# A change to a kernel

A Trainium2 kernel in raw Bass. Each change is traced through the code before it is run; then its result is given, and at the end why.

## The inputs

The reference program's inputs, by name, type and shape:

~~~text
L0_attn_a_x: float32 [4, 1024, 128]
L0_attn_a_w_in: float32 [128, 128]
L0_attn_a_w_x: float32 [128, 96]
L0_attn_a_w_dt: float32 [64, 128]
L0_attn_a_b_dt: float32 [128]
L0_attn_a_A_log: float32 [128, 16]
L0_attn_a_Dp: float32 [128]
L0_attn_b_w_in: float32 [128, 384]
L0_attn_b_b_in: float32 [384]
L0_attn_b_w_conv: float32 [384, 1, 3]
L0_attn_b_b_conv: float32 [384]
L0_attn_b_w1: float32 [3, 64]
L0_attn_b_b1: float32 [64]
L0_attn_b_w2: float32 [64, 64]
L0_attn_b_b2: float32 [64]
L0_attn_b_w3: float32 [64, 128]
L0_attn_b_filt_bias: float32 [128]
L0_attn_b_w_out: float32 [128, 128]
L0_attn_b_b_out: float32 [128]
L0_ffn_Wr: float32 [128, 8]
L0_ffn_br: float32 [8]
L0_ffn_W1: float32 [8, 128, 128]
L0_ffn_b1: float32 [8, 128]
L0_ffn_W2: float32 [8, 128, 128]
L0_ffn_b2: float32 [8, 128]
~~~

## The kernel

This version passes the check below. Parts that the changes do not touch are left out, as marked.

~~~python
from contextlib import ExitStack
import numpy as np
import concourse.bass as bass
from concourse import mybir
F32 = mybir.dt.float32
BF16 = mybir.dt.bfloat16
I32 = mybir.dt.int32
ALU = mybir.AluOpType
ACT = mybir.ActivationFunctionType
AX = mybir.AxisListType.X
P = 128
BATCH, SEQ, D = 4, 1024, 128
TOKENS = BATCH * SEQ
TILES = TOKENS // P
BT = SEQ // P
HALF = SEQ // 2
HT = HALF // P
STATES = 16
RANK = 64
GROUP = P // STATES
GROUPS = D // GROUP
PARTS = 3
QUARTER = 32
QG = QUARTER // GROUP
EXPERTS = 8
# ... lines 26 to 28 left out
DT_MIN, DT_MAX = 0.001, 0.1
EPS = 1e-5
WIDE = D + 1
ZEROED = 16 * (3 * BATCH + 1)
C_ID, C_FLIP, C_TRI = 0, P, 2 * P
C_SEL = 3 * P
C_RED = C_SEL + QG * P
# ... lines 36 to 46 left out
        for part in range(PARTS):
# ... lines 48 to 56 left out
class Plan:
# ... lines 58 to 63 left out
    def sb(self, name, shape, dt=F32):
        return self.memory.enter_context(self.nc.sbuf_tensor(name, shape, dt))
    def dma_sem(self, name):
        return self.ctx.enter_context(self.nc.semaphore(name))
    def sem(self, owner, name):
        s = self.dma_sem(name)
        self.owned[owner].append(s)
        return s
    def sems(self, owner, names):
        return [self.sem(owner, n) for n in names.split()]
    def on(self, engine):
        return self.stages[engine].append
    def run(self):
        with self.nc.Block() as block:
            for name in self.ENGINES:
                def program(eng, name=name):
                    for s in self.owned[name]:
                        eng.sem_inc(s, CREDIT)
# ... lines 82 to 85 left out
def need(eng, sem, count):
    eng.wait_ge(sem, count + CREDIT)
def alone(plan, eng, name):
    eng.sem_inc(plan.passed[name], 1)
def bank(ps, i, n=1):
    return ps[:, i * HALF:(i + n) * HALF]
def build(nc, t):
    with ExitStack() as ctx:
        ps = ctx.enter_context(nc.psum_tensor("ps", [P, 8 * HALF], F32))
        plan = Plan(nc, ctx, ctx)
        m = {"x": plan.sb("x", [P, TOKENS]),
             "const": plan.sb("const", [P, C_END]),
             "tri": plan.sb("tri", [P, P], BF16), "ones": plan.sb("ones", [P, P], BF16),
             "neg_half": plan.sb("neg_half", [P, TILES]),
             "stats": plan.sb("stats", [P, BT, 6]), "moments": plan.sb("moments", [P, BT, 2]),
             "spread": plan.sb("spread", [P, 3, TILES]), "neg_mean": plan.sb("neg_mean", [P, 3, TILES]),
             "rstd": plan.sb("rstd", [P, 3, TILES]), "shift": plan.sb("shift", [P, 3, TILES]),
             "slots": [nc.dram_tensor(f"slots{i}", (2 * TOKENS, WIDE), F32).ap() for i in range(2)],
             "answers": nc.dram_tensor("answers", (2 * TOKENS, D), F32).ap(),
             "steps": nc.dram_tensor("steps", (P, BATCH * PARTS * SEQ), BF16).ap(),
             "taps": nc.dram_tensor("taps", (1, 4 * P), F32).ap()}
# ... lines 107 to 114 stand in the diff
        mixtures_and_conv(plan2, ps, m, t)
        plan2.run()
def project(plan, ps, m, t):
    x, const = m["x"], m["const"]
# ... lines 119 to 125 stand in the diff
    w_in_t = sb("w_in_t", [P, D])
    w_low = sb("w_low", [RANK, D])
    w_z = sb("w_z", [P, D])
    w_b, w_c = sb("w_b", [P, P]), sb("w_c", [P, P])
    stats, moments = sb("in_stats", [P, 2, HT, 6]), sb("in_moments", [P, 2, HT, 2])
# ... lines 131 to 173 stand in the diff
        act.copy(w_low[:, :], ps[0:RANK, HALF:HALF + D])
        act.copy(w_b[:, :], ps[:, 2 * HALF:2 * HALF + P])
# ... lines 176 to 206 stand in the diff
            for i in range(HT):
                dve.bn_aggr(moments[:, q, i, :], stats[:, q, i, :])
            dve.drain()
            dve.tensor_scalar(spread[:, q, :], moments[:, q, :, 1], EPS, None, ALU.add).then_inc(moments_done, 1)
        def normalize(b, q):
            need(dve, rstd_done, b * 2 + (q + 1))
            need(dve, xt_psum, b * 2 + q - 1)
            for i in range(HT):
# ... lines 215 to 241 stand in the diff
        rep = lambda a: a.rearrange("p (n o) -> p n o", o=1).broadcast_to([P, STATES, GROUP])
        pe.matmul(ps[0:RANK, HALF:HALF + D], w_x[:, 0:RANK], w_in_t[:, :], start=True, stop=True)
        pe.matmul(ps[:, 2 * HALF:2 * HALF + P], w_in_t[:, :], rep(w_x[:, RANK:RANK + STATES]), start=True, stop=True)
        pe.matmul(ps[:, 3 * HALF:3 * HALF + P], w_in_t[:, :], rep(w_x[:, RANK + STATES:]), start=True,
                  stop=True).then_inc(fold_psum, 1)
        need(pe, fold_done, 2)
        pe.matmul(ps[:, 4 * HALF:4 * HALF + D], w_low[:, :], w_dt[:, :], start=True, stop=True).then_inc(fold_psum, 1)
        need(pe, fold_done, 3)
        def transpose(b, q):
            need(pe, xn_ready, b * 2 + (q + 1))
            need(pe, xt_ready, b * 2 + q - 1)
            for i in range(HT):
                last = pe.transpose(ps[:, q * HALF + i * P:q * HALF + (i + 1) * P], xn[:, q, i * D:(i + 1) * D], ident)
            last.then_inc(xt_psum, 1)
        def products(b, q):
            need(pe, xt_ready, b * 2 + (q + 1))
            for w, at, full, taken in ((w_z, 2, z_psum, z_taken), (w_in, 3, u_psum, u_taken),
# ... lines 259 to 362 stand in the diff
LAG = 7
LAST_SUM = (GROUPS - 1 + LAG) % GROUPS
def before(u, same):
    j = u - 1
    while not same(j % GROUPS):
        j -= 1
    return j
def upto(u, on_dve):
    mine = [v for v in range(GROUPS) if (v in ON_DVE) == on_dve]
    return (u // GROUPS) * len(mine) + sum(1 for v in mine if v <= u % GROUPS)
def scan(plan, ps, m, t):
    x, const, u_all = m["x"], m["const"], m["u"]
    inp, c_rows, sel, red, stack = m["inp"], m["c_rows"], m["sel"], m["red"], m["stack"]
# ... lines 376 to 383 stand in the diff
    prod_pool = plan.sem("gpsimd", "prod_pool")
    n_dve, n_pool = len(ON_DVE), GROUPS - len(ON_DVE)
    group = lambda u: QG * (u % QUARTERS) + u // QUARTERS
    slot = lambda u: bank(ps, 2 * SLOTS[u], 2)
# ... lines 388 to 396 stand in the diff
            need(pe, scanned, b * GROUPS + before(u, lambda v: SLOTS[v] == SLOTS[u]) + 1)
            g = group(u)
            for q in range(2):
                last = pe.matmul(bank(ps, 2 * SLOTS[u] + q), sel[0:PARTS * QUARTER, (g % QG) * P:(g % QG + 1) * P],
                                 stack[:, g // QG, bass.ds(b * SEQ + q * HALF, HALF)], start=True, stop=True)
            last.then_inc(dt_psum, 1)
        def state_sum(b, r):
            need_products(pe, b, QUARTERS * r + QUARTERS - 1)
            if r == 0:
                need(pe, x_added, b)
            for q in range(2):
                for c in range(QUARTERS):
                    last = pe.matmul(ps[c * QUARTER:(c + 1) * QUARTER, (6 + q) * HALF:(7 + q) * HALF],
                                     red[:, r * QUARTER:(r + 1) * QUARTER],
                                     h[:, (QUARTERS * r + c) * SEQ + q * HALF:(QUARTERS * r + c) * SEQ + (q + 1) * HALF],
                                     start=r == 0, stop=r == QG - 1)
            last.then_inc(summed, 1)
        def back_to_tokens(b):
            need(pe, y_taken, b + 1)
            for i in range(BT):
                last = pe.transpose(ps[:, 6 * HALF + i * P:6 * HALF + (i + 1) * P], y_t[:, i * P:(i + 1) * P], ident)
            last.then_inc(y_psum, 1)
# ... lines 419 to 426 left out
        for b in range(BATCH):
            pe.wait_ge(m["stacked"][b], 16 * PARTS)
# ... lines 429 to 437 left out
    def _(act):
        act.activation(warm[:, :], m["bias_p"][:, 0:1], ACT.Exp)
        with act.Fori(0, BATCH) as b:
            for u in range(GROUPS):
                need(act, dt_psum, b * GROUPS + (u + 1))
                act.activation(slot(u), slot(u), ACT.Exp, scale=m["scale_p"][:, group(u):group(u) + 1],
                               bias=m["bias_p"][:, group(u):group(u) + 1]).then_inc(decay_ready, 1)
    def multiply(eng, done, b, u):
# ... lines 446 to 448 left out
        eng.tensor_tensor(h[:, u * SEQ:(u + 1) * SEQ], h[:, u * SEQ:(u + 1) * SEQ], c_rows[:, bass.ds(b * SEQ, SEQ)],
                          ALU.mult).then_inc(done, 1)
    @plan.on("vector")
    def _(dve):
# ... lines 453 to 457 left out
        def add_to_x(b):
            need(dve, y_psum, b + 1)
            cols = bass.ds(b * SEQ, SEQ)
# ... lines 461 to 481 left out
    def _(pool):
        with pool.Fori(0, BATCH) as b:
            for u in range(GROUPS):
                if u not in ON_DVE:
                    multiply(pool, prod_pool, b, u)
def late_memory(plan, m, t):
    sb = plan.sb
    for name, shape, dt in (
            ("w_r", [P, EXPERTS], F32), ("b_r", [P, EXPERTS], F32), ("b1", [P, EXPERTS], F32), ("b2", [P, EXPERTS * D], F32),
            ("rx", [P, 2, SEQ], F32), ("rx_t", [P, 2, SEQ], F32), ("gated", [P, 2, BT, WIDE], F32), ("back", [P, BATCH, SEQ], F32),
            ("logit", [P, BT, EXPERTS], F32), ("top", [P, BT], F32), ("below", [P, 2, BT, EXPERTS], F32),
            ("prob", [P, 2, BT, EXPERTS], F32), ("ranked", [P, BT, EXPERTS], F32), ("first", [P, 2, BT], F32),
            ("onehot", [P, 2, BT, EXPERTS], BF16), ("own", [P, EXPERTS], F32), ("prior", [P, 2, EXPERTS], BF16),
# ... lines 495 to 502 left out
    def _(sp):
        for dst, src in ((m["w_r"], t["f_Wr"]), (m["b_r"], t["f_br"].rearrange("(o e) -> o e", o=1).broadcast_to([P, EXPERTS])),
                         (m["b1"], t["f_b1_t"]),
                         (m["b2"], t["f_b2"].rearrange("(o e) d -> o (e d)", o=1).broadcast_to([P, EXPERTS * D]))):
            sp.dma_start(dst[:, :], src).then_inc(m["router_in"], 16)
def statistics(dve, m, use, b):
    tiles = bass.ds(b * BT, BT) if not isinstance(b, int) else slice(b * BT, (b + 1) * BT)
    for i in range(BT):
        dve.bn_stats(m["stats"][:, i, :], m["x"][:, bass.ds(b * SEQ + i * D, D)])
    dve.drain()
    for i in range(BT):
        dve.bn_aggr(m["moments"][:, i, :], m["stats"][:, i, :])
    dve.drain()
    dve.tensor_scalar(m["spread"][:, use, tiles], m["moments"][:, :, 1], EPS, None, ALU.add)
    return dve.tensor_scalar(m["neg_mean"][:, use, tiles], m["moments"][:, :, 0], -1.0, None, ALU.mult)
def deviations(pool, m, use, first, rows, chained, count):
    tiles = slice(first * BT, (first + rows) * BT)
    pool.tensor_tensor(m["rstd"][:, use, tiles], m["spread"][:, use, tiles], m["neg_half"][:, 0:rows * BT],
                       ALU.pow).then_inc(chained, 1)
    need(pool, chained, count)
    return pool.tensor_tensor(m["shift"][:, use, tiles], m["neg_mean"][:, use, tiles], m["rstd"][:, use, tiles], ALU.mult)
class Router:
    TRANSPOSED, LOGITS, COUNTS = 0, 6, 7
    def __init__(self, plan, ps, m, tr):
        self.plan, self.ps, self.m, self.tr = plan, ps, m, tr
        self.moments = plan.sem("vector", "r_moments")
        self.rstd = plan.sem("gpsimd", "r_rstd")
# ... lines 530 to 536 left out
    def normalize(self, dve, n):
        m, use = self.m, 0 if n < BATCH else 2
        need(dve, self.rstd, 1 if n < BATCH else n - BATCH + 2)
        need(dve, self.tr.full, self.tr.at("r", n - 2))
        need(dve, self.gated, (n - 1) * BT)
        for i in range(BT):
            tile = n % BATCH * BT + i
            dve.tensor_scalar(m["rx"][:, n % 2, i * D:(i + 1) * D], m["x"][:, tile * D:(tile + 1) * D],
                              m["rstd"][:, use, tile:tile + 1], m["shift"][:, use, tile:tile + 1],
                              ALU.mult, ALU.add).then_inc(self.normal, 1)
    def transpose(self, pe, n):
        self.tr.transpose(pe, "r", n, self.m["rx"][:, n % 2, :], self.normal, n * BT + 1)
    def copy(self, act, n):
        need(act, self.logit_psum, n - 1)
        self.tr.copy(act, "r", n, self.m["rx_t"][:, n % 2, :])
# ... lines 552 to 558 left out
    def choose(self, dve, n):
        m, q = self.m, n % 2
        wide = lambda a: a.rearrange("p (i o) -> p i o", o=1).broadcast_to([P, BT, EXPERTS])
# ... lines 562 to 584 left out
            dve.tensor_tensor(m["prior"][:, 1 - q, :], m["prior"][:, q, :], m["own"][:, :], ALU.add)
    def probabilities(self, act, n):
        need(act, self.below, n + 1)
        need(act, self.placed, n - 1)
        act.activation(self.m["prob"][:, n % 2, :, :], self.m["below"][:, n % 2, :, :], ACT.Exp).then_inc(self.exp, 1)
# ... lines 590 to 600 left out
    def place(self, dve, n):
# ... lines 602 to 605 left out
        dve.drain()
# ... lines 607 to 611 left out
        dve.drain()
        dve.tensor_reduce(m["pos"][:, :], m["cum"][:, :, :], AX, ALU.add)
        dve.drain()
# ... lines 615 to 617 left out
        dve.drain()
# ... lines 619 to 621 left out
        dve.drain()
        dve.scalar_tensor_tensor(out=m["offset"][:, :], in0=m["row"][:, :], scalar=float(EXPERTS * CAP), in1=token,
                                 op0=ALU.add, op1=ALU.subtract)
        dve.drain()
        dve.tensor_tensor(m["offset"][:, :], m["offset"][:, :], m["kept"][:, :], ALU.mult)
        dve.drain()
# ... lines 628 to 630 left out
        dve.tensor_tensor(m["put"][:, q, :], m["offset"][:, :], token, ALU.add).then_inc(self.placed, 1)
    def gate_rows(self, act, n):
        m, q = self.m, n % 2
        need(act, self.gate, n + 1)
        if n >= 2:
            act.wait_ge(*self.scattered(n - 2))
        for i in range(BT):
            act.activation(m["gated"][:, q, i, 0:D], m["rx"][:, q, i * D:(i + 1) * D], ACT.Copy,
                           scale=m["gate"][:, q, i:i + 1]).then_inc(self.gated, 1)
    def scatter(self, pool, n):
        m, q = self.m, n % 2
        need(pool, self.placed, n + 1)
        if n == 0:
            pool.wait_ge(m["zeroed"], ZEROED)
        for i in range(BT):
            need(pool, self.gated, n * BT + i + 1)
            pool.indirect_dma_start(out=m["slots"][n // BATCH], out_offset=bass.IndirectOffsetOnAxis(m["put"][:, q, i:i + 1], 0),
                                    in_=m["gated"][:, q, i, :], in_offset=None).then_inc(self.put_done[n % BATCH], 16)
class Transposer:
    def __init__(self, plan, ps, m, order):
        self.ps, self.m, self.order = ps, m, order
        self.full, self.left = plan.sem("tensor", "tr_full"), plan.sem("scalar", "tr_left")
    def at(self, who, n):
        return 2 * (self.order.index((who, n)) + 1) if n >= 0 else 0
    def transpose(self, pe, who, n, src, ready, first):
        at = self.at(who, n)
        for i in range(BT):
            if i % HT == 0:
                need(pe, self.left, at - 3 + i // HT)
            need(pe, ready, first + (i if who != "v" else 0))
            last = pe.transpose(self.ps[:, i * P:(i + 1) * P], src[:, i * D:(i + 1) * D], self.m["const"][:, C_ID:C_ID + P])
            if i % HT == HT - 1:
                last.then_inc(self.full, 1)
    def copy(self, act, who, n, dst):
        at = self.at(who, n)
        for h in range(2):
            need(act, self.full, at - 1 + h)
            act.copy(dst[:, h * HALF:(h + 1) * HALF], bank(self.ps, h)).then_inc(self.left, 1)
    def need_copy(self, pe, who, n, h=1):
        need(pe, self.left, self.at(who, n) - 1 + h)
class Experts:
    ROWS, HIDDEN, REPLY = 0, 2, 4
    PAIRS = EXPERTS // 2
    def __init__(self, plan, ps, m, t, router):
        self.plan, self.ps, self.m, self.t, self.router = plan, ps, m, t, router
        self.rows_psum, self.hidden_psum, self.reply_psum = plan.sems("tensor", "e_rows_psum e_hidden_psum e_reply_psum")
        self.rows_t, self.hidden = plan.sems("scalar", "e_rows_t e_hidden")
        self.reply, self.home = plan.sems("vector", "e_reply e_home")
# ... lines 679 to 703 left out
    def tensor(self, pe, layer):
        m, ps, ident = self.m, self.ps, self.m["const"][:, C_ID:C_ID + P]
        with pe.Fori(0, self.PAIRS // 2) as c:
            for k in range(2):
                e = c * 4 + (layer * EXPERTS + 2 * k)
                pe.wait_ge(self.rows_in[k], c * 16 + (layer * (self.PAIRS // 2) + 1) * 16)
                for q in range(2):
                    need(pe, self.rows_t, e + (q - 1))
                    for j in range(HT):
                        last = pe.transpose(ps[:, (self.ROWS + q) * HALF + j * P:(self.ROWS + q) * HALF + (j + 1) * P],
# ... lines 714 to 721 left out
                for q in range(2):
                    need(pe, self.hidden, e + (q + 1))
                    need(pe, self.reply, e + (q - 1))
                    for j in range(HT):
                        last = pe.matmul(ps[:, (self.REPLY + q) * HALF + j * D:(self.REPLY + q) * HALF + (j + 1) * D],
                                         m["hidden"][:, q, j * P:(j + 1) * P], m["e_w2"][:, 2 * k + q, :], start=True, stop=True)
                    last.then_inc(self.reply_psum, 1)
    def scalar(self, act, layer):
        m, ps = self.m, self.ps
        with act.Fori(0, self.PAIRS) as c:
# ... lines 732 to 736 left out
            for q in range(2):
                need(act, self.hidden_psum, e + (q + 1))
                need(act, self.reply_psum, e + (q - 1))
                act.activation(m["hidden"][:, q, :], bank(ps, self.HIDDEN + q), ACT.Relu,
                               bias=m["b1"][:, bass.ds(c * 2 + q, 1)]).then_inc(self.hidden, 1)
    def vector(self, dve, layer):
        m, ps = self.m, self.ps
# ... lines 744 to 768 left out
class Answers:
    def __init__(self, plan, m, experts):
        self.m, self.experts = m, experts
        self.got = [plan.dma_sem(f"got{b}") for b in range(BATCH)]
        self.added = plan.sem("vector", "a_added")
    def fetch(self, sp, layer):
        sp.wait_ge(self.experts.sent, (layer + 1) * self.experts.all_sent)
        for b in range(BATCH):
            need(sp, self.added, (layer - 1) * BATCH + b + 1)
            sp.dma_start(self.m["back"][:, b, :].rearrange("p (i d) -> p i d", d=D),
                         self.m["answers"][TOKENS + b * SEQ:TOKENS + (b + 1) * SEQ, :].rearrange("(i p) d -> p i d", p=P)).then_inc(self.got[b], 16)
    def add(self, dve, layer, b):
        m = self.m
        dve.wait_ge(self.got[b], (layer + 1) * 16)
        for i in range(BT):
            tile = b * BT + i
            last = dve.scalar_tensor_tensor(out=m["x"][:, tile * D:(tile + 1) * D], in0=m["back"][:, b, i * D:(i + 1) * D],
                                            scalar=m["weight"][:, tile:tile + 1], in1=m["x"][:, tile * D:(tile + 1) * D],
                                            op0=ALU.mult, op1=ALU.add)
        last.then_inc(self.added, 1)
class Conv:
    U0, Y, U2, OUT = 2, 2, 4, 4
    PAD = TAPS - 1
    def __init__(self, plan, ps, m, t, tr):
        self.plan, self.ps, self.m, self.t, self.tr = plan, ps, m, t, tr
        sb = plan.sb
# ... lines 795 to 802 left out
        self.u = sb("c_u", [P, 2, 2, self.PAD + SEQ])
        self.s, self.v, self.vt, self.z = sb("c_s", [P, 2, 2, SEQ]), sb("c_v", [P, 2, SEQ]), sb("c_vt", [P, 2, SEQ]), sb("c_z", [P, 2, SEQ])
        self.weights_in, self.taps_out, self.taps_in = plan.dma_sem("c_weights_in"), plan.dma_sem("taps_out"), plan.dma_sem("taps_in")
        self.cleared, self.rstd, self.v_done, self.biased = plan.sems("gpsimd", "c_cleared c_rstd c_v c_biased")
        self.mlp_psum, self.flip_psum, self.u_psum, self.y_psum, self.o_psum = plan.sems(
            "tensor", "c_mlp_psum c_flip_psum c_u_psum c_y_psum c_o_psum")
        self.mlp_exp, self.row_abs, self.toep_done, self.normal, self.u_done, self.s_first = plan.sems(
            "scalar", "c_mlp_exp c_row_abs c_toep c_normal c_u c_s_first")
        self.mlp, self.moments, self.s_done, self.y_read, self.z_done, self.x_done = plan.sems(
            "vector", "c_mlp c_moments c_s c_y_read c_z c_x")
    def load(self, sp):
        t, by_one = self.t, lambda a: a.rearrange("(f o) -> f o", o=1)
        loads = ((self.w_in[:, :, :], t["b_w_in"].rearrange("d (s e) -> d s e", s=3)[:, 0:3:2, :]), (self.b_in[:, :], t["b_b_in_t"]),
                 (self.w_tap[:, :, :], t["b_w_conv"].rearrange("(s e) o j -> e s (o j)", s=3)[:, 0:3:2, :]),
                 (self.b_tap[:, :], t["b_b_conv_t"]), (self.w1[:, :], t["b_w1"]), (self.w2[:, :], t["b_w2"]),
                 (self.w3[:, :], t["b_w3"]), (self.b1[:, :], by_one(t["b_b1"])), (self.b2[:, :], by_one(t["b_b2"])),
                 (self.filt_bias[:, :], by_one(t["b_filt_bias"])),
                 (self.row[:, 0, :], t["b_filt_bias"].rearrange("(o f) -> o f", o=1)),
                 (self.w_out[:, :], t["b_w_out"]), (self.b_out[:, :], t["b_b_out"].rearrange("(o f) -> o f", o=1).broadcast_to([P, D])))
        self.n_weights = 16 * len(loads)
        for dst, src in loads:
            sp.dma_start(dst, src).then_inc(self.weights_in, 16)
    def filter_sync(self, sp):
        taps = self.m["taps"]
        sp.wait_ge(self.m["zeroed"], ZEROED)
        need(sp, self.mlp, 5)
        sp.dma_start(taps[:, P - 1:2 * P - 1], self.row[:, 2, :]).then_inc(self.taps_out, 16)
        sp.wait_ge(self.taps_out, 16)
        shifted = bass.AP(tensor=taps.tensor, offset=taps.offset, ap=[[1, P], [1, 2 * P]])
        sp.dma_start(self.flipped[:, :], shifted).then_inc(self.taps_in, 16)
    def clear(self, pool):
        pool.memset(self.time0[:, :], 0.0)
        pool.memset(self.u[:, :, :, 0:self.PAD], 0.0).then_inc(self.cleared, 1)
    def filter_tensor(self, pe):
        at = lambda i: slice((2 + i) * HALF, (2 + i) * HALF + 1)
        pe.wait_ge(self.weights_in, self.n_weights)
# ... lines 839 to 843 left out
        pe.matmul(self.ps[0:1, 4 * HALF:4 * HALF + D], self.col[:, 1, 3:4], self.w3[:, :], start=True, stop=True).then_inc(self.mlp_psum, 1)
# ... lines 845 to 848 left out
    def filter_scalar(self, act):
        act.wait_ge(self.weights_in, self.n_weights)
        act.activation(self.row[:, 1, :], self.row[:, 0, :], ACT.Abs).then_inc(self.row_abs, 1)
        for layer in range(2):
            need(act, self.mlp, 2 * layer + 1)
            act.activation(self.col[:, layer, 1:2], self.col[:, layer, 0:1], ACT.Exp, scale=-1.0).then_inc(self.mlp_exp, 1)
        need(act, self.row_abs, 1)
        act.activation(self.row[:, 1, :], self.row[:, 1, :], ACT.Exp, scale=-0.0).then_inc(self.mlp_exp, 1)
    def toeplitz_scalar(self, act):
        need(act, self.flip_psum, 1)
        act.copy(self.toep[:, :], self.ps[:, 5 * HALF:5 * HALF + 2 * P]).then_inc(self.toep_done, 1)
    def filter_vector(self, dve):
        dve.wait_ge(self.weights_in, self.n_weights)
        for layer, bias in ((0, self.b1), (1, self.b2)):
            c = lambda i: self.col[:, layer, i:i + 1]
            need(dve, self.mlp_psum, layer + 1)
            dve.tensor_tensor(c(0), self.ps[0:FW, (2 + layer) * HALF:(2 + layer) * HALF + 1], bias[:, :], ALU.add).then_inc(self.mlp, 1)
            need(dve, self.mlp_exp, layer + 1)
            dve.tensor_scalar(c(1), c(1), 1.0, None, ALU.add)
            dve.drain()
            dve.reciprocal(c(2), c(1))
            dve.drain()
            dve.tensor_tensor(c(3), c(0), c(2), ALU.mult).then_inc(self.mlp, 1)
        need(dve, self.mlp_exp, 3)
        need(dve, self.mlp_psum, 3)
        dve.tensor_tensor(self.row[:, 2, :], self.ps[0:1, 4 * HALF:4 * HALF + D], self.row[:, 1, :], ALU.mult).then_inc(self.mlp, 1)
    def normalize(self, act, b):
        need(act, self.rstd, b + 1)
        need(act, self.tr.full, self.tr.at("c", b - 2))
        for i in range(BT):
            tile = b * BT + i
            act.activation(self.xn[:, b % 2, i * D:(i + 1) * D], self.m["x"][:, tile * D:(tile + 1) * D], ACT.Identity,
                           scale=self.m["rstd"][:, 1, tile:tile + 1], bias=self.m["shift"][:, 1, tile:tile + 1]).then_inc(self.normal, 1)
    def transpose(self, pe, b):
        self.tr.transpose(pe, "c", b, self.xn[:, b % 2, :], self.normal, b * BT + 1)
    def copy(self, act, b):
        need(act, self.u_psum, 2 * b - 2)
        self.tr.copy(act, "c", b, self.xt[:, b % 2, :])
    def streams(self, pe, b):
        for s, at in enumerate((self.U0, self.U2)):
# ... lines 889 to 892 left out
            for q in range(2):
                self.tr.need_copy(pe, "c", b, q)
                last = pe.matmul(bank(self.ps, at + q), self.w_in[:, s, :], self.xt[:, b % 2, q * HALF:(q + 1) * HALF],
                                 start=True, stop=True)
            last.then_inc(self.u_psum, 1)
    def take_streams(self, act, b):
        q = b % 2
        for s, at in enumerate((self.U0, self.U2)):
            need(act, self.u_psum, 2 * b + s + 1)
            need(act, self.s_done, 2 * b - 2 + s)
            act.activation(self.u[:, q, s, self.PAD:], bank(self.ps, at, 2), ACT.Identity,
                           bias=self.b_in[:, 2 * s:2 * s + 1]).then_inc(self.u_done, 1)
    def first_tap(self, act, b):
        q = b % 2
        for s in range(2):
            need(act, self.u_done, 2 * b + s + 1)
            need(act, self.z_done, b - 1)
            act.activation(self.s[:, q, s, :], self.u[:, q, s, 0:SEQ], ACT.Identity, scale=self.w_tap[:, s, 0:1],
                           bias=self.b_tap[:, 2 * s:2 * s + 1]).then_inc(self.s_first, 1)
    def taps(self, dve, b):
# ... lines 913 to 997 left out
    def _(sp):
        conv.load(sp)
        conv.filter_sync(sp)
        for layer in range(2):
            experts.sync(sp, layer)
            answers.fetch(sp, layer)
        for b in range(BATCH):
            need(sp, answers.added, BATCH + b + 1)
            sp.dma_start(t["out"][b:b + 1, :, :].rearrange("b (i p) d -> p (b i) d", p=P),
                         m["x"][:, b * SEQ:(b + 1) * SEQ].rearrange("p (i d) -> p i d", d=D)).then_inc(out_done, 16)
        sp.wait_ge(out_done, 16 * BATCH)
    @plan.on("tensor")
    def _(pe):
        pe.wait_ge(m["router_in"], 16 * 4)
        row_steps((lambda b: router.transpose(pe, b), 0), (lambda b: router.count(pe, b), 1), (lambda b: router.logits(pe, b), 0))
        conv.filter_tensor(pe)
        conv.toeplitz_tensor(pe)
        experts.tensor(pe, 0)
        row_steps((lambda b: conv.output(pe, b), 2),
                  (lambda b: conv.transpose(pe, b), 0), (lambda b: conv.v_transpose(pe, b), 1),
                  (lambda b: conv.streams(pe, b), 0), (lambda b: router.count(pe, second(b)), 3),
                  (lambda b: conv.long_conv(pe, b), 1),
                  (lambda b: router.transpose(pe, second(b)), 2), (lambda b: router.logits(pe, second(b)), 2))
        experts.tensor(pe, 1)
    @plan.on("scalar")
    def _(act):
        row_steps((lambda b: router.probabilities(act, b), 1),
                  (lambda b: router.copy(act, b), 0), (lambda b: router.gate_rows(act, b), 1))
        conv.filter_scalar(act)
        conv.toeplitz_scalar(act)
        experts.scalar(act, 0)
        row_steps((lambda b: conv.normalize(act, b), 0), (lambda b: conv.copy(act, b), 0), (lambda b: conv.v_copy(act, b), 1),
                  (lambda b: conv.take_streams(act, b), 0), (lambda b: router.probabilities(act, second(b)), 3),
                  (lambda b: conv.first_tap(act, b), 0), (lambda b: router.gate_rows(act, second(b)), 3),
                  (lambda b: router.copy(act, second(b)), 2))
        experts.scalar(act, 1)
# ... lines 1034 to 1095 left out
~~~

## The check

Each version is built for the chip and then run in the instruction-level simulator with its race detector on. The run must end, and the outputs must be finite and agree with the reference within bounds. A version can fail by a data race, a semaphore race, a deadlock, NaN or inf, wrong values, a read of memory that it has not written, or a refusal by the build. The simulator fills memory that was never written with NaN and refuses most reads of bytes that still belong to an earlier tile.

## Change 1, to the kernel above

~~~diff
--- before.py
+++ after.py
@@ -107,8 +107,8 @@
         with ExitStack() as early:
             plan.memory = early
             m["zeroed"] = plan.dma_sem("zeroed")
+            m["skip"], m["skip_in"] = plan.sb("skip", [P, 1]), plan.dma_sem("skip_in")
             project(plan, ps, m, t)
-            step(plan, ps, m, t)
             scan(plan, ps, m, t)
             plan.run()
         plan2 = Plan(nc, ctx, ctx, "2")
@@ -119,7 +119,7 @@
     sb = plan.sb
     ident = const[:, C_ID:C_ID + P]
     m["states"] = states = sb("states", [P, GROUPS * SEQ])
-    m["exp_z"], m["sp"] = exp_z, relu_z = states[:, GROUPS * SEQ - 2 * TOKENS:GROUPS * SEQ - TOKENS], states[:, GROUPS * SEQ - TOKENS:]
+    exp_z, sp_all = states[:, GROUPS * SEQ - 2 * TOKENS:GROUPS * SEQ - TOKENS], states[:, GROUPS * SEQ - TOKENS:]
     m["inp"], m["c_rows"], m["u"] = inp, c_rows, u = sb("inp", [P, TOKENS]), sb("c_rows", [P, TOKENS]), sb("u", [P, TOKENS])
     zero = sb("zero", [P, BT * WIDE])
     w_in, w_x, w_dt, b_dt = sb("w_in", [P, D]), sb("w_x", [P, RANK + 2 * STATES]), sb("w_dt", [RANK, D]), sb("b_dt", [P, 1])
@@ -131,43 +131,85 @@
     spread, rstd = sb("in_spread", [P, 2, HT]), sb("in_rstd", [P, 2, HT])
     m["scratch"] = scratch = sb("scratch", [P, 3 * SEQ])
     xn, xn_t, abs_z = (scratch[:, i * SEQ:(i + 1) * SEQ].rearrange("p (q s) -> p q s", q=2) for i in range(3))
+    a_neg = sb("a_neg", [P, STATES])
+    a_range = sb("a_range", [P, P])
+    a_p = sb("a_p", [P, GROUPS])
+    m["scale_p"], m["bias_p"] = scale_p, bias_p = sb("scale_p", [P, GROUPS]), sb("bias_p", [P, GROUPS])
+    m["sel"], m["red"] = sb("sel", [P, QG * P], BF16), sb("red", [P, QG * QUARTER])
+    part, rest = sb("part", [P, PARTS * SEQ], BF16), sb("rest", [P, SEQ])
+    dtu = sb("dtu", [P, SEQ])
+    m["stack"] = stack = sb("stack", [PARTS * QUARTER, QUARTER // GROUP, TOKENS], BF16)
     x_in = [plan.dma_sem(f"x_in{b}") for b in range(BATCH)]
-    weights_in, consts_in = plan.dma_sem("weights_in"), plan.dma_sem("consts_in")
-    zero_made, half_made, rstd_done = plan.sems("gpsimd", "zero_made half_made rstd_done")
-    tri_made, moments_done, xn_ready, z_taken = plan.sems("vector", "tri_made moments_done xn_ready z_taken")
-    fold_psum, xt_psum, z_psum, u_psum, b_psum, c_psum = plan.sems("tensor", "fold_psum xt_psum z_psum u_psum b_psum c_psum")
-    fold_done, xt_ready, abs_done, u_taken, b_taken, c_taken, exp_done = plan.sems(
-        "scalar", "fold_done xt_ready abs_done u_taken b_taken c_taken exp_done")
-    m["exp_done"] = exp_done
+    weights_in, ident_in, consts_in, a_in = (plan.dma_sem(n) for n in ("weights_in", "ident_in", "consts_in", "a_in"))
+    steps_out = plan.dma_sem("steps_out")
+    m["stacked"] = stacked = [plan.dma_sem(f"stacked{b}") for b in range(BATCH)]
+    zero_made, half_made, rstd_done, rest_done = plan.sems("gpsimd", "zero_made half_made rstd_done rest_done")
+    moments_done, xn_ready, z_taken, a_made, sp_done, dtu_done, lo_done, inp_done = plan.sems(
+        "vector", "moments_done xn_ready z_taken a_made sp_done dtu_done lo_done inp_done")
+    fold_psum, xt_psum, z_psum, u_psum, b_psum, c_psum, q_psum = plan.sems(
+        "tensor", "fold_psum xt_psum z_psum u_psum b_psum c_psum q_psum")
+    fold_done, xt_ready, abs_done, u_taken, b_taken, c_taken, exp_done, a_exp, ln_done, hi_done, mid_done = plan.sems(
+        "scalar", "fold_done xt_ready abs_done u_taken b_taken c_taken exp_done a_exp ln_done hi_done mid_done")
+    parts_free = plan.sem("sync", "parts_free")
     @plan.on("sync")
     def _(sp):
         for b in range(BATCH):
             sp.dma_start(x[:, b * SEQ:(b + 1) * SEQ].rearrange("p (i d) -> p i d", d=D),
                          t["x"][b:b + 1, :, :].rearrange("b (i p) d -> p (b i) d", p=P)).then_inc(x_in[b], 16)
+        sp.dma_start(a_neg[:, :], t["a_A_log"]).then_inc(a_in, 16)
+        sp.dma_start(a_p[:, :], t["a_A_log_p"]).then_inc(a_in, 16)
+        sp.dma_start(m["skip"][:, :], t["a_Dp"].rearrange("(d o) -> d o", o=1)).then_inc(m["skip_in"], 16)
         need(sp, zero_made, 1)
+        def clear(dst, b):
+            wide = dst.shape[1]
+            sp.dma_start(dst[b * SEQ:(b + 1) * SEQ, :].rearrange("(p j) d -> p (j d)", p=P),
+                         zero[:, 0:BT * wide]).then_inc(m["zeroed"], 16)
+        sp.dma_start(m["taps"][:, :], zero[0:1, 0:4 * P]).then_inc(m["zeroed"], 16)
+        for b in range(BATCH):
+            need(sp, lo_done, b + 1)
+            sp.dma_start(m["steps"][:, b * PARTS * SEQ:(b + 1) * PARTS * SEQ], part[:, :]).then_inc(steps_out, 16)
+            sp.wait_ge(steps_out, b * 16 + 16)
+            sp.sem_inc(parts_free, 1)
+            for a in range(PARTS):
+                sp.dma_start(stack[a * QUARTER:(a + 1) * QUARTER, :, b * SEQ:(b + 1) * SEQ],
+                             m["steps"][:, (b * PARTS + a) * SEQ:(b * PARTS + a + 1) * SEQ].rearrange(
+                                 "(q r) s -> r q s", r=QUARTER)).then_inc(stacked[b], 16)
         for dst in m["slots"] + [m["answers"][TOKENS:, :]]:
             for b in range(BATCH):
-                wide = dst.shape[1]
-                sp.dma_start(dst[b * SEQ:(b + 1) * SEQ, :].rearrange("(p j) d -> p (j d)", p=P),
-                             zero[:, 0:BT * wide]).then_inc(m["zeroed"], 16)
-        sp.dma_start(m["taps"][:, :], zero[0:1, 0:4 * P]).then_inc(m["zeroed"], 16)
+                clear(dst, b)
     @plan.on("gpsimd")
     def _(pool):
         pool.memset(m["neg_half"][:, :], -0.5).then_inc(half_made, 1)
         pool.memset(m["ones"][:, :], 1.0)
         pool.memset(zero[:, :], 0.0).then_inc(zero_made, 1)
         need(pool, half_made, 1)
-        with pool.Fori(0, BATCH) as b:
+        def remainder(b):
+            need(pool, hi_done, b + 1)
+            need(pool, lo_done, b)
+            alone(plan, pool, "gpsimd")
+            pool.tensor_tensor(rest[:, :], sp_all[:, bass.ds(b * SEQ, SEQ)], part[:, 0:SEQ], ALU.subtract).then_inc(rest_done, 1)
+        def deviation(b):
             for q in range(2):
                 need(pool, moments_done, b * 2 + (q + 1))
                 pool.tensor_tensor(rstd[:, q, :], spread[:, q, :], m["neg_half"][:, 0:HT], ALU.pow).then_inc(rstd_done, 1)
+        deviation(0)
+        deviation(1)
+        with pool.Fori(1, BATCH - 1) as b:
+            for q in range(2):
+                need(pool, moments_done, b * 2 + (q + 3))
+                pool.tensor_tensor(rstd[:, q, :], spread[:, q, :], m["neg_half"][:, 0:HT], ALU.pow).then_inc(rstd_done, 1)
+                if q == 0:
+                    remainder(b - 1)
+        remainder(BATCH - 2)
+        remainder(BATCH - 1)
     @plan.on("scalar")
     def _(act):
-        act.dma_start(const[:, :], t["table"]).then_inc(consts_in, 16)
         act.dma_start(w_in[:, :], t["a_w_in"]).then_inc(weights_in, 16)
+        act.dma_start(const[:, 0:P], t["table"][:, 0:P]).then_inc(ident_in, 16)
         act.dma_start(w_x[:, :], t["a_w_x"]).then_inc(weights_in, 16)
         act.dma_start(w_dt[:, :], t["a_w_dt"]).then_inc(weights_in, 16)
         act.dma_start(b_dt[:, :], t["a_b_dt"].rearrange("(d o) -> d o", o=1)).then_inc(weights_in, 16)
+        act.dma_start(const[:, P:], t["table"][:, P:]).then_inc(consts_in, 16)
         need(act, fold_psum, 1)
         act.copy(w_in_t[:, :], ps[:, 0:D]).then_inc(fold_done, 1)
         need(act, fold_psum, 2)
@@ -176,31 +218,58 @@
         act.copy(w_c[:, :], ps[:, 3 * HALF:3 * HALF + P]).then_inc(fold_done, 1)
         need(act, fold_psum, 3)
         act.copy(w_z[:, :], ps[:, 4 * HALF:4 * HALF + D]).then_inc(fold_done, 1)
-        with act.Fori(0, BATCH) as b:
+        def logarithm(b):
+            need(act, exp_done, b * 2 + 2)
+            cols = bass.ds(b * SEQ, SEQ)
+            act.activation(exp_z[:, cols], exp_z[:, cols], ACT.Ln, bias=1.0).then_inc(ln_done, 1)
+        def first_part(b):
+            need(act, sp_done, b + 1)
+            need(act, parts_free, b)
+            act.copy(part[:, 0:SEQ], sp_all[:, bass.ds(b * SEQ, SEQ)]).then_inc(hi_done, 1)
+        def second_part(b):
+            need(act, rest_done, b + 1)
+            act.copy(part[:, SEQ:2 * SEQ], rest[:, :]).then_inc(mid_done, 1)
+        def tokens(b):
             for q in range(2):
                 need(act, xt_psum, b * 2 + (q + 1))
                 need(act, c_psum, b * 2 + q - 1)
                 act.copy(xn_t[:, q, :], bank(ps, q)).then_inc(xt_ready, 1)
+        def projections(b, q):
+            cols = bass.ds(b * SEQ + q * HALF, HALF)
+            need(act, z_psum, b * 2 + (q + 1))
+            act.activation(abs_z[:, q, :], bank(ps, 2), ACT.Abs, bias=b_dt[:, 0:1]).then_inc(abs_done, 1)
+            need(act, u_psum, b * 2 + (q + 1))
+            act.copy(u[:, cols], bank(ps, 3)).then_inc(u_taken, 1)
+            need(act, b_psum, b * 2 + (q + 1))
+            act.copy(inp[:, cols], bank(ps, 4)).then_inc(b_taken, 1)
+            need(act, c_psum, b * 2 + (q + 1))
+            act.copy(c_rows[:, cols], bank(ps, 5)).then_inc(c_taken, 1)
+        def exponentials(b):
             for q in range(2):
-                cols = bass.ds(b * SEQ + q * HALF, HALF)
-                need(act, z_psum, b * 2 + (q + 1))
-                act.activation(abs_z[:, q, :], bank(ps, 2), ACT.Abs, bias=b_dt[:, 0:1]).then_inc(abs_done, 1)
-                need(act, u_psum, b * 2 + (q + 1))
-                act.copy(u[:, cols], bank(ps, 3)).then_inc(u_taken, 1)
-                need(act, b_psum, b * 2 + (q + 1))
-                act.copy(inp[:, cols], bank(ps, 4)).then_inc(b_taken, 1)
-                need(act, c_psum, b * 2 + (q + 1))
-                act.copy(c_rows[:, cols], bank(ps, 5)).then_inc(c_taken, 1)
                 need(act, abs_done, b * 2 + (q + 1))
-                act.activation(exp_z[:, cols], abs_z[:, q, :], ACT.Exp, scale=-1.0).then_inc(exp_done, 1)
+                act.activation(exp_z[:, bass.ds(b * SEQ + q * HALF, HALF)], abs_z[:, q, :], ACT.Exp,
+                               scale=-1.0).then_inc(exp_done, 1)
+        tokens(0)
+        projections(0, 0)
+        projections(0, 1)
+        exponentials(0)
+        act.wait_ge(a_in, 32)
+        act.activation(a_neg[:, :], a_neg[:, :], ACT.Exp)
+        act.activation(a_p[:, :], a_p[:, :], ACT.Exp).then_inc(a_exp, 1)
+        with act.Fori(1, BATCH) as b:
+            logarithm(b - 1)
+            tokens(b)
+            projections(b, 0)
+            first_part(b - 1)
+            projections(b, 1)
+            second_part(b - 1)
+            exponentials(b)
+        logarithm(BATCH - 1)
+        first_part(BATCH - 1)
+        second_part(BATCH - 1)
     @plan.on("vector")
     def _(dve):
-        dve.wait_ge(consts_in, 16)
-        dve.tensor_copy(m["tri"][:, :], const[:, C_TRI:C_TRI + P])
-        dve.tensor_copy(m["sel"][:, :], const[:, C_SEL:C_SEL + QG * P])
-        dve.tensor_copy(m["red"][:, :], const[:, C_RED:C_RED + QG * QUARTER]).then_inc(tri_made, 1)
-        dve.wait_ge(weights_in, 16 * 4)
-        def statistics(b, q):
+        def statistics_of(b, q):
             for i in range(HT):
                 dve.bn_stats(stats[:, q, i, :], x[:, bass.ds(b * SEQ + (q * HT + i) * D, D)])
             dve.drain()
@@ -215,27 +284,78 @@
                 last = dve.tensor_scalar(xn[:, q, i * D:(i + 1) * D], x[:, bass.ds(b * SEQ + (q * HT + i) * D, D)],
                                          moments[:, q, i, 0:1], rstd[:, q, i:i + 1], ALU.subtract, ALU.mult)
             last.then_inc(xn_ready, 1)
-        for b in range(BATCH):
-            dve.wait_ge(x_in[b], 16)
-            if b == 0:
-                statistics(0, 0)
-                normalize(0, 0)
-                statistics(0, 1)
-                normalize(0, 1)
-        with dve.Fori(0, BATCH - 1) as b:
-            for q in range(2):
-                statistics(b + 1, q)
-                need(dve, abs_done, b * 2 + (q + 1))
-                dve.tensor_scalar(relu_z[:, bass.ds(b * SEQ + q * HALF, HALF)], bank(ps, 2), b_dt[:, 0:1], 0.0,
-                                  ALU.add, ALU.max).then_inc(z_taken, 1)
-                normalize(b + 1, q)
+        def positive(b, q):
+            need(dve, abs_done, b * 2 + (q + 1))
+            dve.tensor_scalar(sp_all[:, bass.ds(b * SEQ + q * HALF, HALF)], bank(ps, 2), b_dt[:, 0:1], 0.0,
+                              ALU.add, ALU.max).then_inc(z_taken, 1)
+        def softplus(b):
+            cols = bass.ds(b * SEQ, SEQ)
+            dve.drain()
+            need(dve, ln_done, b + 1)
+            dve.tensor_tensor(sp_all[:, cols], sp_all[:, cols], exp_z[:, cols], ALU.add).then_inc(sp_done, 1)
+        def step_times_u(b):
+            cols = bass.ds(b * SEQ, SEQ)
+            dve.drain()
+            need(dve, q_psum, b)
+            need(dve, u_taken, b * 2 + 2)
+            dve.scalar_tensor_tensor(out=dtu[:, :], in0=sp_all[:, cols], scalar=DT_MIN / (DT_MAX - DT_MIN), in1=u[:, cols],
+                                     op0=ALU.add, op1=ALU.mult).then_inc(dtu_done, 1)
+        def third_part(b):
+            need(dve, mid_done, b + 1)
+            dve.tensor_tensor(part[:, 2 * SEQ:], rest[:, :], part[:, SEQ:2 * SEQ], ALU.subtract).then_inc(lo_done, 1)
+        def input_rows(b):
+            cols = bass.ds(b * SEQ, SEQ)
+            need(dve, q_psum, b + 1)
+            dve.tensor_tensor(inp[:, cols], inp[:, cols], bank(ps, 6, 2), ALU.mult).then_inc(inp_done, 1)
+        dve.wait_ge(x_in[0], 16)
         for q in range(2):
-            need(dve, abs_done, (BATCH - 1) * 2 + q + 1)
-            dve.tensor_scalar(relu_z[:, (BATCH - 1) * SEQ + q * HALF:(BATCH - 1) * SEQ + (q + 1) * HALF], bank(ps, 2),
-                              b_dt[:, 0:1], 0.0, ALU.add, ALU.max).then_inc(z_taken, 1)
+            statistics_of(0, q)
+        for q in range(2):
+            normalize(0, q)
+        dve.wait_ge(consts_in, 16)
+        dve.tensor_copy(m["tri"][:, :], const[:, C_TRI:C_TRI + P])
+        dve.tensor_copy(m["sel"][:, :], const[:, C_SEL:C_SEL + QG * P])
+        dve.tensor_copy(m["red"][:, :], const[:, C_RED:C_RED + QG * QUARTER])
+        dve.wait_ge(x_in[1], 16)
+        dve.wait_ge(weights_in, 16 * 4)
+        for q in range(2):
+            statistics_of(1, q)
+            positive(0, q)
+            normalize(1, q)
+        need(dve, a_exp, 1)
+        dve.tensor_scalar(a_neg[:, :], a_neg[:, :], -1.0, None, ALU.mult)
+        dve.tensor_scalar(scale_p[:, :], a_p[:, :], -(DT_MAX - DT_MIN), None, ALU.mult)
+        dve.tensor_scalar(bias_p[:, :], a_p[:, :], -DT_MIN, None, ALU.mult)
+        dve.drain()
+        rep = a_neg[:, :].rearrange("p (n o) -> p n o", o=1).broadcast_to([P, STATES, GROUP])
+        dve.tensor_scalar(a_range[:, :].rearrange("p (n j) -> p n j", j=GROUP), rep, DT_MAX - DT_MIN, None,
+                          ALU.mult).then_inc(a_made, 1)
+        dve.wait_ge(x_in[2], 16)
+        dve.wait_ge(x_in[3], 16)
+        with dve.Fori(1, BATCH - 1) as b:
+            statistics_of(b + 1, 0)
+            softplus(b - 1)
+            positive(b, 0)
+            step_times_u(b - 1)
+            normalize(b + 1, 0)
+            statistics_of(b + 1, 1)
+            positive(b, 1)
+            normalize(b + 1, 1)
+            third_part(b - 1)
+            input_rows(b - 1)
+        softplus(BATCH - 2)
+        step_times_u(BATCH - 2)
+        positive(BATCH - 1, 0)
+        positive(BATCH - 1, 1)
+        third_part(BATCH - 2)
+        input_rows(BATCH - 2)
+        softplus(BATCH - 1)
+        step_times_u(BATCH - 1)
+        third_part(BATCH - 1)
+        input_rows(BATCH - 1)
     @plan.on("tensor")
     def _(pe):
-        pe.wait_ge(consts_in, 16)
+        pe.wait_ge(ident_in, 16)
         pe.wait_ge(weights_in, 16 * 4)
         pe.transpose(ps[:, 0:D], w_in[:, :], ident).then_inc(fold_psum, 1)
         need(pe, fold_done, 1)
@@ -259,104 +379,23 @@
                                        (w_b, 4, b_psum, b_taken), (w_c, 5, c_psum, c_taken)):
                 need(pe, taken, b * 2 + q)
                 pe.matmul(bank(ps, at), w[:, :], xn_t[:, q, :], start=True, stop=True).then_inc(full, 1)
-        with pe.Fori(0, BATCH) as b:
+        def step_products(b):
+            need(pe, dtu_done, b + 1)
+            need(pe, inp_done, b)
+            for q in range(2):
+                last = pe.matmul(bank(ps, 6 + q), a_range[:, :], dtu[:, q * HALF:(q + 1) * HALF], start=True, stop=True)
+            last.then_inc(q_psum, 1)
+        for q in range(2):
+            transpose(0, q)
+        for q in range(2):
+            products(0, q)
+        with pe.Fori(1, BATCH) as b:
             for q in range(2):
                 transpose(b, q)
-            for q in range(2):
-                products(b, q)
-def step(plan, ps, m, t):
-    sp_all, exp_z, inp, u = m["sp"], m["exp_z"], m["inp"], m["u"]
-    sb = plan.sb
-    a_neg = sb("a_neg", [P, STATES])
-    a_range, a_min = sb("a_range", [P, P]), sb("a_min", [P, P])
-    a_p = sb("a_p", [P, GROUPS])
-    m["scale_p"], m["bias_p"] = scale_p, bias_p = sb("scale_p", [P, GROUPS]), sb("bias_p", [P, GROUPS])
-    m["sel"], m["red"] = sb("sel", [P, QG * P], BF16), sb("red", [P, QG * QUARTER])
-    part = sb("part", [P, 2, PARTS * SEQ], BF16)
-    rest = m["scratch"][:, 0:2 * SEQ].rearrange("p (q s) -> p q s", q=2)
-    spu = m["scratch"][:, 2 * SEQ:]
-    m["stack"] = stack = sb("stack", [PARTS * QUARTER, QUARTER // GROUP, TOKENS], BF16)
-    a_in, steps_out = plan.dma_sem("a_in"), plan.dma_sem("steps_out")
-    m["stacked"] = stacked = [plan.dma_sem(f"stacked{b}") for b in range(BATCH)]
-    a_exp, ln_done, hi_done, mid_done = plan.sems("scalar", "a_exp ln_done hi_done mid_done")
-    a_made, sp_done, lo_done, inp_done = plan.sems("vector", "a_made sp_done lo_done inp_done")
-    rest_done, spu_done = plan.sems("gpsimd", "rest_done spu_done")
-    q_psum = plan.sem("tensor", "q_psum")
-    parts_free = plan.sem("sync", "parts_free")
-    @plan.on("sync")
-    def _(sp):
-        for b in range(BATCH):
-            need(sp, lo_done, b + 1)
-            sp.dma_start(m["steps"][:, b * PARTS * SEQ:(b + 1) * PARTS * SEQ],
-                         part[:, b % 2, :]).then_inc(steps_out, 16)
-            sp.wait_ge(steps_out, b * 16 + 16)
-            sp.sem_inc(parts_free, 1)
-            for a in range(PARTS):
-                sp.dma_start(stack[a * QUARTER:(a + 1) * QUARTER, :, b * SEQ:(b + 1) * SEQ],
-                             m["steps"][:, (b * PARTS + a) * SEQ:(b * PARTS + a + 1) * SEQ].rearrange(
-                                 "(q r) s -> r q s", r=QUARTER)).then_inc(stacked[b], 16)
-    @plan.on("scalar")
-    def _(act):
-        act.dma_start(a_neg[:, :], t["a_A_log"]).then_inc(a_in, 16)
-        act.dma_start(a_p[:, :], t["a_A_log_p"]).then_inc(a_in, 16)
-        act.wait_ge(a_in, 32)
-        act.activation(a_neg[:, :], a_neg[:, :], ACT.Exp)
-        act.activation(a_p[:, :], a_p[:, :], ACT.Exp).then_inc(a_exp, 1)
-        for b in range(BATCH):
-            cols = slice(b * SEQ, (b + 1) * SEQ)
-            need(act, m["exp_done"], b * 2 + 2)
-            act.activation(exp_z[:, cols], exp_z[:, cols], ACT.Ln, bias=1.0).then_inc(ln_done, 1)
-        with act.Fori(0, BATCH // 2) as bb:
-            for q in range(2):
-                need(act, sp_done, bb * 2 + (q + 1))
-                need(act, parts_free, bb * 2 + q - 1)
-                act.copy(part[:, q, 0:SEQ], sp_all[:, bass.ds((bb * 2 + q) * SEQ, SEQ)]).then_inc(hi_done, 1)
-            for q in range(2):
-                need(act, rest_done, bb * 2 + (q + 1))
-                act.copy(part[:, q, SEQ:2 * SEQ], rest[:, q, :]).then_inc(mid_done, 1)
-    @plan.on("vector")
-    def _(dve):
-        need(dve, a_exp, 1)
-        dve.tensor_scalar(a_neg[:, :], a_neg[:, :], -1.0, None, ALU.mult)
-        dve.tensor_scalar(scale_p[:, :], a_p[:, :], -(DT_MAX - DT_MIN), None, ALU.mult)
-        dve.tensor_scalar(bias_p[:, :], a_p[:, :], -DT_MIN, None, ALU.mult)
-        dve.drain()
-        rep = a_neg[:, :].rearrange("p (n o) -> p n o", o=1).broadcast_to([P, STATES, GROUP])
-        dve.tensor_scalar(a_range[:, :].rearrange("p (n j) -> p n j", j=GROUP), rep, DT_MAX - DT_MIN, None, ALU.mult)
-        dve.tensor_scalar(a_min[:, :].rearrange("p (n j) -> p n j", j=GROUP), rep, DT_MIN, None, ALU.mult).then_inc(a_made, 1)
-        for b in range(BATCH):
-            cols = slice(b * SEQ, (b + 1) * SEQ)
-            need(dve, ln_done, b + 1)
-            dve.tensor_tensor(sp_all[:, cols], sp_all[:, cols], exp_z[:, cols], ALU.add).then_inc(sp_done, 1)
-        with dve.Fori(0, BATCH // 2) as bb:
-            for q in range(2):
-                cols = bass.ds((bb * 2 + q) * SEQ, SEQ)
-                need(dve, mid_done, bb * 2 + (q + 1))
-                dve.tensor_tensor(part[:, q, 2 * SEQ:], rest[:, q, :], part[:, q, SEQ:2 * SEQ], ALU.subtract).then_inc(lo_done, 1)
-                need(dve, q_psum, bb * 2 + (q + 1))
-                dve.tensor_tensor(inp[:, cols], inp[:, cols], bank(ps, 6, 2), ALU.mult).then_inc(inp_done, 1)
-    @plan.on("gpsimd")
-    def _(pool):
-        with pool.Fori(0, BATCH // 2) as bb:
-            for q in range(2):
-                cols = bass.ds((bb * 2 + q) * SEQ, SEQ)
-                need(pool, hi_done, bb * 2 + (q + 1))
-                need(pool, lo_done, bb * 2 + q - 1)
-                alone(plan, pool, "gpsimd")
-                pool.tensor_tensor(rest[:, q, :], sp_all[:, cols], part[:, q, 0:SEQ], ALU.subtract).then_inc(rest_done, 1)
-                need(pool, q_psum, bb * 2 + q)
-                alone(plan, pool, "gpsimd")
-                pool.tensor_tensor(spu[:, :], sp_all[:, cols], u[:, cols], ALU.mult).then_inc(spu_done, 1)
-    @plan.on("tensor")
-    def _(pe):
-        need(pe, a_made, 1)
-        with pe.Fori(0, BATCH) as b:
-            need(pe, spu_done, b + 1)
-            need(pe, inp_done, b)
-            for q in range(2):
-                pe.matmul(bank(ps, 6 + q), a_range[:, :], spu[:, q * HALF:(q + 1) * HALF], start=True, stop=False)
-                last = pe.matmul(bank(ps, 6 + q), a_min[:, :], u[:, bass.ds(b * SEQ + q * HALF, HALF)], start=False, stop=True)
-            last.then_inc(q_psum, 1)
+            products(b, 0)
+            step_products(b - 1)
+            products(b, 1)
+        step_products(BATCH - 1)
 ON_DVE = (2, 5, 8, 11, 14)
 SLOTS = [u % 3 for u in range(GROUPS - 1)] + [1]
 QUARTERS = D // QUARTER
@@ -376,8 +415,8 @@
     ident = const[:, C_ID:C_ID + P]
     h = m["states"]
     y_t = m["scratch"][:, 0:SEQ]
-    skip, warm = plan.sb("skip", [P, 1]), plan.sb("warm", [P, 1])
-    skip_in = plan.dma_sem("skip_in")
+    skip, skip_in = m["skip"], m["skip_in"]
+    warm = plan.sb("warm", [P, 1])
     dt_psum, summed, y_psum = plan.sems("tensor", "dt_psum summed y_psum")
     decay_ready = plan.sem("scalar", "decay_ready")
     scanned, prod_dve, y_taken, x_added = plan.sems("vector", "scanned prod_dve y_taken x_added")
@@ -388,9 +427,6 @@
     def need_products(eng, b, u):
         need(eng, prod_dve, b * n_dve + upto(u, True))
         need(eng, prod_pool, b * n_pool + upto(u, False))
-    @plan.on("sync")
-    def _(sp):
-        sp.dma_start(skip[:, :], t["a_Dp"].rearrange("(d o) -> d o", o=1)).then_inc(skip_in, 16)
     @plan.on("tensor")
     def _(pe):
         def broadcast(b, u):
~~~

### Trace

1. The hunks in order.
   - `build`: `skip` and `skip_in` are allocated earlier, and the `step` call goes.
   - `project` allocations: it takes over the `step` buffers. `part` becomes a single buffer, `rest` and `dtu` are new, and `a_min` and `spu` are gone.
   - Sync: after the x loads come the A loads and the skip load, then the taps clear, the step DMAs per batch, and last the twelve clears.
   - Pool: `deviation` and `remainder` are interleaved.
   - Scalar: the table load is split over `ident_in` and `consts_in`. Ln, the first two parts and the projections are pipelined.
   - Vector: the order is new, with `softplus`, `step_times_u`, `third_part` and `input_rows`.
   - Tensor: `step_products` stands between the two `products`, on banks 6 and 7.
   - `scan`: it takes `skip` from `m`, and its sync stage goes.

2. Space. The old `part` took 12288 bytes per partition. The new `part` takes 6144, `rest` 4096 and `dtu` 4096, and `a_min` gives back 512. Growth is 1536 bytes. The large items are states 64 KiB, x/inp/c_rows/u 64, stack 32, scratch 12, the three above 14, const about 4 and zero about 4; with the small ones this is near 203 KiB of about 208. Some sizes are left out, but nothing printed reaches the limit.

3. Arithmetic. Before: `a_range`·(sp·u) + `a_min`·u. Now `dtu` = (sp + DT_MIN/(DT_MAX-DT_MIN))·u, multiplied by A·(DT_MAX-DT_MIN). That expands to A·((DT_MAX-DT_MIN)·sp·u + DT_MIN·u), the same value. Each matmul now has `start=True, stop=True` on its own bank, so no partial sum is needed.

4. Who orders `a_range` for TensorE, now that `need(pe, a_made, 1)` is gone? Its write precedes the loop on VectorE. `softplus` and `step_times_u` both call `dve.drain()` before the instruction that raises `dtu_done`, and PE waits `dtu_done` at b+1. The drain and that wait order it. `sel`, `red` and `tri` are written earlier still. PE reads `sel` after `stacked`, which follows `lo_done`, and that too comes after the drains.

5. The split table. PE waits `ident_in` 16 and its transposes read only columns 0:P. VectorE waits `consts_in` 16 before reading C_TRI, C_SEL and C_RED, all at or above P. `weights_in` still has four DMAs and a wait at 64, the total; `a_in` has two and a wait at 32. No partial count is waited on.

6. VectorE start. Statistics (0,0),(0,1) give `moments_done` 2, and Pool's `deviation(0)` gives `rstd_done` 2. The normalizes need `xt_psum` at -1 and 0, which the credit covers. After them `positive(0,0)` needs `abs_done` 1: Act `projections(0,0)` needs `z_psum` 1, from PE `products(0,0)`. PE `products(0,1)` needs `z_taken` 1, which `positive(0,0)` gives. `normalize(1,0)` needs `rstd_done` 3, from `deviation(1)`, and `xt_psum` 1. `a_exp` comes after `exponentials(0)`, which needs only `abs_done` 2. All move.

7. Loop b=1, tested for a cycle. Act `logarithm(0)` needs `exp_done` 2 and gives `ln_done` 1. VectorE does `statistics_of(2,0)` and `softplus(0)`, giving `sp_done` 1. Act `tokens(1)` needs `xt_psum` 3 and 4, from batch 1 rows already normalized. PE `products(1,0)` needs `z_taken` 2, done before the loop. Act `projections(1,0)` gives `abs_done` 3, and VectorE `positive(1,0)` gives `z_taken` 3. `step_times_u(0)` needs `q_psum` 0 and `u_taken` 2 and gives `dtu_done` 1. PE `step_products(0)` then runs, and `products(1,1)` finds `z_taken` 3.
   Pool: `moments_done` 5, pow, `remainder(0)` on `hi_done` 1. Act `first_part(0)` follows `projections(1,0)` and needs `parts_free` 0. Pool's second pow needs `moments_done` 6, from `statistics_of(2,1)`, ahead of any VectorE wait on it. `normalize(2,1)` needs `rstd_done` 6, which waits behind `remainder(0)`; that needs only `projections(1,0)` and `sp_done`, neither behind `normalize(2,1)`. Then `mid_done` 1, `third_part(0)`, and `input_rows(0)` on `q_psum` 1. The trip closes.

8. Loop b=2. `first_part(1)` needs `parts_free` 1: sync raises it after `lo_done` 1 and the steps DMA, independent of this trip. `step_products(1)` needs `inp_done` 1, from trip 1. Pool's count is b*2+q+3 = 7 and 8, batch 3's statistics. VectorE and Pool leave after b=2; Act and PE do b=3.
   At b=3, Act needs `ln_done`'s source `exp_done` 6. VectorE's tail gives `softplus(2)`, `step_times_u(2)`, then both positives. PE `products(3,1)` needs `z_taken` 7, from `positive(3,0)`. Pool runs `remainder(2)`, `remainder(3)`. The tail ends with `dtu_done` 4, `q_psum` 4, `inp_done` 4. No deadlock.

9. Is single-buffered `part` overwritten too soon? `first_part(b)` waits `parts_free` b, raised after batch b-1's DMA has its full 16. `second_part` follows it on Act, and `third_part` follows through `hi_done`, `rest_done`, `mid_done`. `rest`: Pool waits `lo_done` b, and `third_part(b-1)` comes after `mid_done`, so both readers are done. `dtu`: the write waits `q_psum` b, after the matmuls of b-1.

10. Same-engine reads on VectorE: `softplus` reads `sp_all` after a drain, and `step_times_u` drains again. `add` then `mult` with tensors in SBUF is legal. `input_rows` has one PSUM input. Pool reads only SBUF.

11. `input_rows(3)` reads `inp` copied by Act, though PE has waited `b_taken` only to 7. `softplus(3)` waited `ln_done` 4, and that Ln comes after `need(act, exp_done, 8)`; those exponentials follow the copy on Act's strict FIFO. Ordered.

12. Does scan overwrite `exp_z`/`sp_all`, or banks 0 to 5? VectorE enters scan after `third_part(3)`, behind Pool's and Act's last reads. PE enters after `dtu_done` 4, which follows `positive(3,1)` and, through `ln_done` 4, Act's last bank reads. Banks 6 and 7 are rewritten only after products that depend on VectorE having passed `input_rows(3)`.

13. The late clears: still 3·4+1 DMAs, total `ZEROED`. `zero` sits in the early memory and is now read later, after batch 3's stack DMAs. How plan 1 closes is left out. Printed plan 2 users wait `zeroed`, yet a late tile over `zero` could be written before that. By time, the whole scan separates them. The missing wait was already missing, so the move only shortens the margin.

14. `skip` is loaded under `skip_in`, one DMA, same name in scan; the waiting line is left out.

15. Weighed: every new handoff has a closing wait, and no count is off. The riskiest new access is `first_part` rewriting `part`, closed by `need(act, parts_free, b)`. Residual risk lies in the late `zero` reads and in the space sum. The forecast is a pass.

Verdict before the run: it passes the check (chance of passing: 84 in 100).

### Result

The version failed with a data race.

~~~text
RaceCondition: Single-core race (core 0)
WRITE(c_u) without proper synchronization with prior op READ(zero) that updates zeroed to 144, but this WRITE only waited on zeroed >= 0. The prior op is SDMA packets on HWDGE queue of SP (qSPDynamicHW) engines 0,1,2,3,4,5,6,7,8,9,10,11,12,13,14,15 (#31 on engine 0).
Prior Instruction I-97 :  SP DMACopy out=[dt.float32@slots1_set+396288:[[1032, 128], [1, 1032]]] in=[dt.float32@zero_set:[[1032, 128], [1, 1032]]] queue=qSPDynamicHW mode=Copy oob_is_err=True cce_op=AluOpType.bypass single_packet=False ant_dge_precooked=True  update:S[zeroed]+=16
Current Instruction I-3789 :  PL Memset out=[dt.float32@c_u_set:[[4104, 128], [1026, 4], [1, 2]]] mode=Const constant=0  update:S[c_cleared]++1
~~~

## Trying a fix

Step 13 found it: `zero` is read by clear I-97, slots1 batch 3, raising `zeroed` to 144, the ninth of thirteen. Pool's `c_u` memset I-3789 waited for `zeroed` 0. Every engine that may overwrite early memory needs the full `ZEROED` before plan 2, not only `clear`.

~~~diff
--- before.py
+++ after.py
@@ -111,4 +111,6 @@
             project(plan, ps, m, t)
             scan(plan, ps, m, t)
+            for name in ("sync", "tensor", "scalar", "vector", "gpsimd"):
+                plan.on(name)(lambda eng: eng.wait_ge(m["zeroed"], ZEROED))
             plan.run()
         plan2 = Plan(nc, ctx, ctx, "2")
~~~

All five engines end plan 1 only after the thirteen clears, 13 times 16 = 208 = `ZEROED`, so no late tile can overwrite `zero` during a read, whatever the left-out close of `run` does. The clears depend on none of these waits, which rules out a new cycle. No buffer grows. The remaining risk is a hidden second race in plan 2, or a left-out stage convention; both weigh little. Chance of passing: 87 in 100.

The patched version passed the check.

The run confirms that waiting for all thirteen zeroing DMAs before plan 2 removes the race and causes no deadlock; the patched version was not run on a chip. It cures the fault and keeps the late clears, giving up their overlap with plan 2. "Every engine [...] needs the full `ZEROED`" is too strong: an order carried from one engine's wait also serves. The older waits in `scatter` and `filter_sync` are now redundant.

## Why change 1 failed

Deciding rule: issuing a DMA does not finish its read; a compute instruction may overwrite memory that a DMA of SP's queue reads only after a completion wait that covers that read. The Trainium skill's DMA page gives this. Before the change, waits on the later `steps` and `stack` DMAs of SP's queue covered the clears' reads; now no printed wait in plan 1 covers the reads of the twelve clears that were moved to the end.

On a chip no wait orders the pair either. Yet the reported memset writes 0.0 over zeros, and a whole scan lies between, so harm from this pair is unlikely. Whether other late buffers overlap `zero` is not printed; not run.

The trace in hindsight. Step 13 found the place and then dismissed it: "The missing wait was already missing, so the move only shortens the margin." In the passing kernel SP issued the clears before the `steps`, `stack` and `skip` DMAs. Later DMAs on that queue were waited for, by `sp.wait_ge(steps_out, b * 16 + 16)` and by PE's `stacked` wait. Within one ring a later packet's write comes after an earlier packet's read, so on the engines they shared these waits covered the reads of `zero`. The diff puts every one of those DMAs ahead of the twelve clears of `slots` and `answers`; only the small `taps` clear still precedes the `steps` and `stack` DMAs. Step 13 notes that the clears now follow the stack DMAs, but neither it nor step 14, on `skip`, sees that the waits on those DMAs therefore stop covering the clears.

The same step says "Printed plan 2 users wait `zeroed`". That holds for `scatter` and `filter_sync`, but it does not protect `zero`: `pool.memset(self.u[:, :, :, 0:self.PAD], 0.0)` has no wait, and the step itself allows that a late tile could be written first. "By time, the whole scan separates them" is duration, not order. Step 15 then left it as residual risk, and its "every new handoff has a closing wait" does not hold for the bytes of `zero`.

To carry over. When DMAs are moved to the end of a queue's program and their source buffer is freed afterwards, look for a completion wait on them, or on a later DMA of that queue covering the same engines, before the memory is reused. Waits on DMAs now issued earlier no longer count.
